# A change to a kernel

A Trainium2 kernel in raw Bass. Each change is traced through the code before it is run; then its result is given, and at the end why.

## The inputs

From the reference program:

~~~python
kernel_name = 'mk_macaron_d2_jaxref_r8_8a33c1'
~~~

The reference program's inputs, by name, type and shape:

~~~text
L0_attn_x: float32 [4, 512, 128]
L0_attn_in_proj_w: float32 [512, 128]
L0_attn_conv_w: float32 [256, 1, 4]
L0_attn_conv_b: float32 [256]
L0_attn_x_proj_w: float32 [33, 256]
L0_attn_dt_proj_w: float32 [256, 1]
L0_attn_dt_proj_b: float32 [256]
L0_attn_A_log: float32 [256, 16]
L0_attn_D: float32 [256]
L0_attn_out_proj_w: float32 [128, 256]
L0_ffn_w1_w: float32 [512, 128]
L0_ffn_w1_s: float32 [512]
L0_ffn_w2_w: float32 [512, 128]
L0_ffn_w2_s: float32 [512]
L0_ffn_h1_w: float32 [512, 512]
L0_ffn_h1_s: float32 [512]
L0_ffn_h2_w: float32 [512, 512]
L0_ffn_h2_s: float32 [512]
L0_ffn_w3_w: float32 [128, 512]
L0_ffn_w3_s: float32 [128]
L1_attn_Wq: float32 [128, 1024]
L1_attn_bq: float32 [1024]
L1_attn_Wkv: float32 [128, 256]
L1_attn_bkv: float32 [256]
L1_attn_Wo: float32 [1024, 128]
L1_ffn_gate_w: float32 [64, 128]
L1_ffn_gate_bias: float32 [64]
L1_ffn_Wg: float32 [64, 88, 128]
L1_ffn_Wu: float32 [64, 88, 128]
L1_ffn_Wd: float32 [64, 128, 88]
L1_ffn_Sg: float32 [176, 128]
L1_ffn_Su: float32 [176, 128]
L1_ffn_Sd: float32 [128, 176]
~~~

## The kernel

This version passes the check below. Parts that the changes do not touch are left out, as marked.

~~~python
from contextlib import ExitStack
import numpy as np
import concourse.bass as bass
from concourse import mybir
P = 128
T = 512
NB = 4
NT = T * NB
HID = 512
HC = HID // P
DS = 16
MC = 2
HEADS = 8
E, I = 64, 88
NG = 8
CH = E * I // P
PAIRS = CH // 2
NTT = NT // P
EPS = 1e-5
MASKED = 1e30
GONE = -3e38
F32 = mybir.dt.float32
F32R = mybir.dt.float32r
# ... lines 24 to 29 stand in the diff
NCOL = 75
R_GB, R_BV, NROW = 0, 64, 192
K_ID, K_MASK, K_PE, K_TIE, K_ID64, K_ID32, NCONST = 0, 128, 256, 768, 832, 896, 928
W_G, W_U, W_H1, W_H2, W_3, NW = 0, 512, 1024, 3072, 5120, 5632
M_IN, M_X, M_OUT, NM = 0, 512, 578, 834
A_Q, A_K, A_V, A_O, NA = 0, 1024, 1152, 1280, 2304
S_R, S_G, S_U, NS = 0, 64, 240, 416
def program(nc, d):
    ctx = ExitStack()
    with ctx:
        def keeper(stack):
            return lambda name, shape, dt=F32: stack.enter_context(nc.sbuf_tensor(name, shape, dt))
        def sem(name):
            return ctx.enter_context(nc.semaphore(name))
        sb = keeper(ctx)
        x = sb("x", [P, NT])
        with ExitStack() as s:
            m_h = keeper(s)("m_h", [P, 4, T])
            m_hc = keeper(s)("m_hc", [P, 4, T])
        xn_hi = sb("xn_hi", [P, NT], F32R)
        xn_lo = sb("xn_lo", [P, NT], F32R)
        ln_c = sb("ln_c", [P, NT])
        ln_t = sb("ln_t", [P, NT])
        cols = sb("cols", [P, NCOL])
        rows = sb("rows", [P, NROW])
        const = sb("const", [P, NCONST])
        mean_w = sb("mean_w", [P, P])
        rstd = sb("rstd", [P, NTT])
        unused = sb("unused", [P, 24])
        w3_half = sb("w3_half", [P, 1])
        neg_a = sb("neg_a", [P, MC * DS])
        with ExitStack() as layer:
            lb = keeper(layer)
            wh, wl = lb("wh", [P, NW], F32R), lb("wl", [P, NW], F32R)
            with ExitStack() as s:
                fb = keeper(s)
                w_raw = fb("w_raw", [P, NW])
                f_s = fb("f_s", [P, HC, T])
                f_h = fb("f_h", [P, HC, T])
                hid_hi = fb("hid_hi", [P, 3, HC, T], F32R)
                hid_lo = fb("hid_lo", [P, 3, HC, T], F32R)
            with ExitStack() as s:
                fb = keeper(s)
                m_raw = fb("m_raw", [P, 2 * T])
                dt_b = m_raw[:, :].rearrange("p (m t) -> p m t", m=MC)
# ... lines 75 to 82 stand in the diff
                du = fb("du", [P, MC, NT])
# ... lines 84 to 90 stand in the diff
            ah, al = lb("ah", [P, NA], F32R), lb("al", [P, NA], F32R)
            sh, sl = lb("sh", [P, NS], F32R), lb("sl", [P, NS], F32R)
            sd_h, sd_l = lb("sd_h", [I, 2, P], F32R), lb("sd_l", [I, 2, P], F32R)
            with ExitStack() as s:
                fb = keeper(s)
                a_raw = fb("a_raw", [P, NA])
                e_raw = fb("e_raw", [P, 2, 4, P])
                eh, el = fb("eh", [P, 2, 4, P], F32R), fb("el", [P, 2, 3, P], F32R)
                rwt = fb("rwt", [P, NT], F32R)
                s_raw = fb("s_raw", [P, NS])
                sd_raw = fb("sd_raw", [I, 2, P])
                r_s = fb("r_s", [P, NTT, E])
                r_c = fb("r_c", [P, NTT, E])
                r_t = fb("r_t", [P, NTT * E])
                r_u = fb("r_u", [P, NTT * E])
                r_small = fb("r_small", [P, 4, NTT * NG])
                rw_cat = fb("rw_cat", [P, NTT, 2, E])
                e_s = fb("e_s", [P, 4, T])
                e_p = fb("e_p", [P, 2, T])
                e_h = fb("e_h", [P, 4, T])
                e_hi = fb("e_hi", [P, 4, T], F32R)
                e_lo = fb("e_lo", [P, 4, T], F32R)
            with ExitStack() as s:
                fb = keeper(s)
                xb_hi, xb_lo = fb("xb_hi", [P, T], F32R), fb("xb_lo", [P, T], F32R)
                k_hi, k_lo = fb("k_hi", [P, T], F32R), fb("k_lo", [P, T], F32R)
# ... lines 117 to 127 left out
        ps = ctx.enter_context(nc.psum_tensor("ps", [P, 8, T], F32))
        ident = const[:, K_ID:K_ID + P]
# ... lines 130 to 133 left out
        w_split = sem("w_split")
        w_hi_c = sem("w_hi_c")
        w_split_c = sem("w_split_c")
        stored = sem("stored")
        phase_end = sem("phase_end")
        a_in, a_hi, a_lo = sem("a_in"), sem("a_hi"), sem("a_lo")
        class Signals:
            def __init__(self, sems, base):
                self.sems, self.base = sems, base
            def __getitem__(self, name):
                return self.sems[name]
            def __call__(self, name, n):
                return self.sems[name], self.base[name] + n
        def group(tag, counts, runs):
            sems = {n: sem(f"{tag}_{n}") for n in counts}
            primed.extend(sems.values())
            return [Signals(sems, {n: 1 + k * c for n, c in counts.items()}) for k in range(runs)]
        primed, primed_all = [], sem("primed_all")
        TILES = 2 * NB + CH * NB
        ROUTE_STEPS = 25
        LN = group("ln", dict.fromkeys("mean centred squared var dev inv diag spread normed xn_hi xn_lo".split(), NB), 6)
        F1, F2 = group("ffn", {"gate": 4 * NB, "up": 4 * NB, "silu": 4 * NB, "hidden": 4 * NB, "mid": 8 * NB, "gelu": 8 * NB,
                               "hid_hi": 12 * NB, "hid_lo": 12 * NB, "out": NB, "x_new": NB}, 2)
        E1, E2 = group("moe", {"raw_in0": 32 * PAIRS, "raw_in1": 32 * PAIRS, "small_in": 32, "small_hi": 2, "small_lo": 2,
                               "logits": 2, "scores": 2, "route": ROUTE_STEPS, "routed": 2, "rw_t": 4, "rwt": 4,
                               "spread": CH * NB, "w_hi": 2 * CH, "w_lo": 2 * CH, "x_new": NB}
# ... lines 160 to 167 stand in the diff
        block = ctx.enter_context(nc.Block())
        def end_phase(eng):
            eng.drain().then_inc(phase_end, 1)
        def start_phase(eng, k):
            eng.wait_ge(phase_end, 4 * k)
        def cut(b):
            return slice(b * T, (b + 1) * T)
        def mm3(pe, out, w_hi, w_lo, x_hi, x_lo, start, stop):
            pe.matmul(out, w_hi, x_hi, start=start, stop=False, skip_group_check=True)
            pe.matmul(out, w_hi, x_lo, start=False, stop=False, skip_group_check=True)
            return pe.matmul(out, w_lo, x_hi, start=False, stop=stop, skip_group_check=True)
        def split_hi(act, hi, full):
            return act.activation(hi, full, ACT.Identity)
        def split_lo(eng, lo, full, hi):
            return eng.tensor_tensor(lo, full, hi.bitcast(F32), ALU.subtract)
        loads = []
        def load_table(act, function):
            act.activation(unused[:, len(loads):len(loads) + 1], cols[:, C_EPS:C_EPS + 1], function)
            loads.append(function)
        def ln_pe(pe, L, between=lambda b: None):
            def mean(b):
                pe.matmul(ps[:, b, :], mean_w[:, :], x[:, cut(b)], start=True, stop=True).then_inc(L["mean"], 1)
            def var(b):
                pe.wait_ge(*L("squared", b + 1))
                for t in range(4):
# ... lines 193 to 215 left out
        def ln_dve(dve, L, between=lambda step: None):
# ... lines 217 to 219 left out
            def diagonal(b):
# ... lines 221 to 224 left out
                dve.scalar_tensor_tensor(ln_t[:, cut(b)].rearrange("p (t n) -> p t n", t=4), ident.unsqueeze(1).broadcast_to([P, 4, P]),
                                         float(P), r.unsqueeze(2).broadcast_to([P, 4, P]), ALU.mult, ALU.mult).then_inc(L["diag"], 1)
            def normalise(b):
                dve.wait_ge(*L("spread", b + 1))
                dve.tensor_tensor(ln_c[:, cut(b)], ln_c[:, cut(b)], ps[:, 4 + b, :], ALU.mult).then_inc(L["normed"], 1)
# ... lines 230 to 275 left out
        def one_mean(pe, L, blk, bank=MEAN_BANK):
            pe.matmul(ps[:, bank, :], mean_w[:, :], x[:, blk], start=True, stop=True).then_inc(L["mean"], 1)
        def one_var(pe, L, b, bank=VAR_BANK):
# ... lines 279 to 282 left out
        def one_spread(pe, L, b, bank=SPREAD_BANK):
            pe.wait_ge(*L("diag", b + 1))
            pe.matmul(ps[:, bank, :], mean_w[:, :], one_t, start=True, stop=True).then_inc(L["spread"], 1)
        def one_centre(dve, L, b, blk, bank=MEAN_BANK):
# ... lines 287 to 289 left out
        def one_diagonal(dve, L, b):
# ... lines 291 to 293 left out
            dve.scalar_tensor_tensor(one_t.rearrange("p (t n) -> p t n", t=4), ident.unsqueeze(1).broadcast_to([P, 4, P]),
                                     float(P), one_r.unsqueeze(2).broadcast_to([P, 4, P]), ALU.mult, ALU.mult).then_inc(L["diag"], 1)
        def one_normalise(dve, L, b, bank=SPREAD_BANK):
            dve.wait_ge(*L("spread", b + 1))
            dve.tensor_tensor(one_c, one_c, ps[:, bank, :], ALU.mult).then_inc(L["normed"], 1)
# ... lines 299 to 301 left out
        def one_deviation(act, L, b, bank=VAR_BANK):
# ... lines 303 to 320 left out
        def ffn_blocks(eng, block_):
            block_(0, cut(0), None, cut(1))
            with eng.Fori(1, NB - 1) as i:
                block_(i, bass.ds(i * T, T), bass.ds((i - 1) * T, T), bass.ds((i + 1) * T, T))
            block_(NB - 1, cut(NB - 1), cut(NB - 2), None)
        def ffn_pe(pe, S, L, N):
# ... lines 327 to 337 left out
            def block_(i, blk, before, following):
                for o in range(HC):
                    u = slice(W_U + o * P, W_U + (o + 1) * P)
                    if before is not None and o == 3:
                        pe.wait_ge(*S("x_new", i))
# ... lines 343 to 366 left out
                for k in range(HC):
# ... lines 368 to 370 left out
                    if following is not None and k < HC - 1:
                        if k == 0:
                            pe.wait_ge(*L("xn_lo", i + 2))
                        gate(following, k)
# ... lines 375 to 380 left out
        def ffn_act(act, S, N):
            def block_(i, blk, before, following):
# ... lines 383 to 398 left out
        def ffn_dve(dve, S, N):
            def split(i, layer_, o):
                q = 4 * layer_ + o
                dve.tensor_copy(hid_hi[:, layer_, o, :], f_h[:, o, :]).then_inc(S["hid_hi"], 1)
                dve.wait_ge(*S("hid_hi", 12 * i + q + 1))
                split_lo(dve, hid_lo[:, layer_, o, :], f_h[:, o, :], hid_hi[:, layer_, o, :]).then_inc(S["hid_lo"], 1)
            def block_(i, blk, before, following):
                for o in range(HC):
                    dve.wait_ge(*S("up", 4 * i + o + 1))
                    dve.wait_ge(*S("silu", 4 * i + o + 1))
                    dve.scalar_tensor_tensor(f_h[:, o, :], ps[:, 4 + o, :], cols[:, C_W2 + o:C_W2 + o + 1], f_s[:, o, :],
                                             ALU.mult, ALU.mult).then_inc(S["hidden"], 1)
                    dve.wait_ge(*S("hidden", 4 * i + o + 1))
                    split(i, 0, o)
                    if before is not None and o == 0:
                        one_centre(dve, N, i - 1, before)
                if before is not None:
                    one_diagonal(dve, N, i - 1)
                    one_normalise(dve, N, i - 1)
                for layer_ in (1, 2):
                    for o in range(HC):
                        dve.wait_ge(*S("gelu", 8 * i + 4 * (layer_ - 1) + o + 1))
                        split(i, layer_, o)
                dve.wait_ge(*S("out", i + 1))
                dve.scalar_tensor_tensor(x[:, blk], ps[:, 3, :], w3_half[:, :], x[:, blk], ALU.mult, ALU.add).then_inc(S["x_new"], 1)
            ffn_blocks(dve, block_)
        def ffn_pool(pool, N):
            with pool.Fori(0, NB - 1) as i:
# ... lines 427 to 433 stand in the diff
        def scan_blocks(eng, item, finish):
            for q in range(HEAD):
                item(0, cut(0), q, False)
            with eng.Fori(0, NB - 1) as i:
                blk, following = bass.ds(i * T, T), bass.ds((i + 1) * T, T)
                for q in range(HEAD, ITEMS):
                    item(i, blk, q, False)
                for q in range(HEAD):
                    item(i + 1, following, q, False)
                    finish(i, blk, q)
            for q in range(HEAD, ITEMS):
                item(NB - 1, cut(NB - 1), q, True)
            for q in range(HEAD):
                finish(NB - 1, cut(NB - 1), q)
        def mix_pe(pe, L):
            def in_proj(i, blk):
                after(pe, "conv", 6 * i)
                after(pe, "sz", 2 * i)
                for o in range(2 * MC):
                    w = slice(M_IN + o * P, M_IN + (o + 1) * P)
                    mm3(pe, ps[:, o, :], mh[:, w], ml[:, w], xn_hi[:, blk], xn_lo[:, blk], True, True)\
                        .then_inc(M["inproj"] if o < MC else M["zproj"], 1)
            def x_proj(i):
                for m in range(MC):
# ... lines 458 to 463 stand in the diff
                    last = mm3(pe, ps[:, 5, :], dtw_hi[:, m, :], dtw_lo[:, m, :], g_hi[:, m, :], g_lo[:, m, :], m == 0, m == MC - 1)
                last.then_inc(M["bcdt"], 1)
            one_mean(pe, L, cut(LAST))
            pe.wait_ge(*M("w_lo", 1))
            in_proj(0, cut(0))
            one_var(pe, L, LAST)
            one_spread(pe, L, LAST)
            pe.wait_ge(*M("dt_w", 2))
            pe.wait_ge(*L("xn_lo", NB))
            with pe.Fori(0, NB - 1) as i:
                in_proj(i + 1, bass.ds((i + 1) * T, T))
                x_proj(i)
            x_proj(NB - 1)
# ... lines 477 to 485 stand in the diff
                if q + SPREAD_AHEAD < ITEMS:
# ... lines 487 to 496 stand in the diff
                pe.matmul(ps[:, 4 + m, :], ident, m_hc[:, q % DEEP, :], start=(n == 0), stop=(n == DS - 1),
                          skip_group_check=True).then_inc(M["y_sum"], 1)
            def finish(i, blk, q):
                if q == 4:
                    after(pe, "x_new", i)
                    for m in range(MC):
                        pe.wait_ge(*M("g_lo", 2 * i + m + 1))
                        w = slice(M_OUT + m * P, M_OUT + (m + 1) * P)
                        last = mm3(pe, ps[:, 6, :], mh[:, w], ml[:, w], g_hi[:, m, :], g_lo[:, m, :], m == 0, m == MC - 1)
                    last.then_inc(M["out"], 1)
            pe.wait_ge(*M("sel_set", 1))
            pe.wait_ge(*M("bc_zero", 1))
# ... lines 509 to 518 stand in the diff
                for m in range(MC):
                    act.wait_ge(*M("inproj", 2 * i + m + 1))
                    after(act, "xc", 2 * (i - 1) + m + 1)
                    act.activation(m_y[:, m, :], ps[:, m, :], ACT.Identity, scale=cols[:, C_CONV + 4 * m + 3:C_CONV + 4 * m + 4],
                                   bias=cols[:, C_CB + m:C_CB + m + 1]).then_inc(M["biased"], 1)
            def silus(i, blk, out, name, source, done, count):
                for m in range(MC):
# ... lines 526 to 535 stand in the diff
                                   bias=cols[:, C_DTB + m:C_DTB + m + 1]).then_inc(M["v"], 1)
            load_table(act, ACT.Silu)
# ... lines 538 to 550 stand in the diff
                act.activation(du[:, :, cut(b)], du[:, :, cut(b)], ACT.Exp).then_inc(M["e"], 1)
            for b in range(NB):
                act.wait_ge(*M("e", b + 1))
                act.activation(du[:, :, cut(b)], du[:, :, cut(b)], ACT.Ln, bias=1.0).then_inc(M["ln"], 1)
            act.wait_ge(*M("aexp", 2))
            def item(i, blk, q, last):
                n, m = q // MC, q % MC
                if q == 0:
                    act.wait_ge(*M("dt_b", i + 1))
# ... lines 560 to 569 stand in the diff
                    for m in range(MC):
                        act.wait_ge(*M("gated", 2 * i + m + 1))
                        split_hi(act, g_hi[:, m, :], m_y[:, m, :]).then_inc(M["g_hi"], 1)
            scan_blocks(act, item, finish)
        def mix_dve(dve):
            dve.wait_ge(*M("w_lo", 1))
            for half, (src, dst) in enumerate(((mh, dtw_hi), (ml, dtw_lo))):
                v = src[:, M_X:M_X + 66].rearrange("p (m c) -> p m c", m=MC)[:, :, 0:1].bitcast(F32)
                dve.tensor_copy(dst[:, :, :], v.broadcast_to([P, MC, P])).then_inc(M["dt_w"], 1)
            def conv(i):
                for m in range(MC):
                    dve.wait_ge(*M("biased", 2 * i + m + 1))
                    for s_, j in enumerate((2, 1, 0)):
                        back = 3 - j
                        after(dve, "conv", 6 * i + 3 * m + s_)
                        dve.scalar_tensor_tensor(m_y[:, m, back:T], ps[:, m, 0:T - back], cols[:, C_CONV + 4 * m + j:C_CONV + 4 * m + j + 1],
                                                 m_y[:, m, back:T], ALU.mult, ALU.add).then_inc(M["conv"], 1)
            def split(i, blk):
                for m in range(MC):
                    dve.wait_ge(*M("xc", 2 * i + m + 1))
                    after(dve, "bcdt", i)
                    dve.tensor_copy(g_hi[:, m, :], xc[:, m, blk]).then_inc(M["xc_hi"], 1)
                    dve.wait_ge(*M("xc_hi", 2 * i + m + 1))
                    split_lo(dve, g_lo[:, m, :], xc[:, m, blk], g_hi[:, m, :]).then_inc(M["xc_lo"], 1)
            def after_proj(i, blk):
                dve.wait_ge(*M("bc_hi", i + 1))
                split_lo(dve, bc[2 * DS:4 * DS, blk], ps[0:2 * DS, 4, :], bc[0:2 * DS, blk]).then_inc(M["bc_lo"], 1)
                dve.wait_ge(*M("v", 2 * i + 2))
                dve.scalar_tensor_tensor(du[:, :, blk], dt[:, :, blk], -1.0, dt[:, :, blk], ALU.mult, ALU.min).then_inc(M["nabs"], 1)
            conv(0)
            with dve.Fori(0, NB - 1) as i:
                blk = bass.ds(i * T, T)
                split(i, blk)
                conv(i + 1)
                after_proj(i, blk)
            split(NB - 1, cut(NB - 1))
            after_proj(NB - 1, cut(NB - 1))
            dve.wait_ge(*M("aexp", 1))
            dve.tensor_scalar(neg_a[:, :], neg_a[:, :], -1.0, None, ALU.mult).then_inc(M["aexp"], 1)
            def dt_copy(i, blk):
                dve.tensor_copy(dt_b, dt[:, :, blk]).then_inc(M["dt_b"], 1)
            def softplus_end(b):
                dve.wait_ge(*M("ln", b + 1))
                dve.scalar_tensor_tensor(dt[:, :, cut(b)], dt[:, :, cut(b)], 0.0, du[:, :, cut(b)], ALU.max, ALU.add).then_inc(M["dt"], 1)
            def dt_times_xc(b):
                dve.wait_ge(*M("dt", b + 1))
                dve.tensor_tensor(du[:, :, cut(b)], dt[:, :, cut(b)], xc[:, :, cut(b)], ALU.mult).then_inc(M["du"], 1)
            softplus_end(0)
            dve.wait_ge(*M("dt", 1))
            dt_copy(0, cut(0))
            dt_times_xc(0)
            def input_term(i, blk, q):
                n, m = q // MC, q % MC
                bank = ps[:, B_BANKS[q % DEEP], :]
                dve.wait_ge(*M("b_spread", 32 * i + q + 1))
                dve.tensor_tensor(bank, du[:, m, blk], bank, ALU.mult).then_inc(M["db"], 1)
            def item(i, blk, q, last):
                following = bass.ds((i + 1) * T, T)
                if q == ITEMS - 2 and not last:
                    dve.wait_ge(*M("da", 32 * i + ITEMS))
                    dt_copy(i + 1, following)
                if q + 1 < ITEMS:
                    input_term(i, blk, q + 1)
                elif not last:
                    input_term(i + 1, following, 0)
                dve.wait_ge(*M("da", 32 * i + q + 1))
                dve.wait_ge(*M("db", 32 * i + q + 1))
                after(dve, "hc", 32 * i + q + 1 - DEEP)
                dve.tensor_tensor_scan(m_h[:, q % DEEP, :], m_da[:, q % DEEP, :], ps[:, B_BANKS[q % DEEP], :], 0.0,
                                       ALU.mult, ALU.add).then_inc(M["h"], 1)
                if isinstance(i, int) and i == 0 and q < HEAD:
                    if q % 2 == 0 and q // 2 + 1 < NB:
                        softplus_end(q // 2 + 1)
                    if q % 2 == 1 and q // 2 + 1 < NB:
                        dt_times_xc(q // 2 + 1)
                    if q == HEAD - 1:
                        dve.wait_ge(*M("du", NB))
            def finish(i, blk, q):
                if q == 1:
                    for m in range(MC):
                        dve.wait_ge(*M("y_sum", 32 * i + 31 + m))
                        dve.scalar_tensor_tensor(m_y[:, m, :], xc[:, m, blk], cols[:, C_D + m:C_D + m + 1], ps[:, 4 + m, :],
                                                 ALU.mult, ALU.add).then_inc(M["ylin"], 1)
                if q == 2:
                    for m in range(MC):
                        dve.wait_ge(*M("ylin", 2 * i + m + 1))
                        dve.tensor_tensor(m_y[:, m, :], m_y[:, m, :], sz[:, m, blk], ALU.mult).then_inc(M["gated"], 1)
                if q == 4:
                    for m in range(MC):
                        dve.wait_ge(*M("g_hi", 2 * i + m + 1))
                        split_lo(dve, g_lo[:, m, :], m_y[:, m, :], g_hi[:, m, :]).then_inc(M["g_lo"], 1)
                if q == 7:
                    dve.wait_ge(*M("out", i + 1))
                    dve.tensor_tensor(x[:, blk], x[:, blk], ps[:, 6, :], ALU.add).then_inc(M["x_new"], 1)
            dve.wait_ge(*M("du", 1))
# ... lines 665 to 680 stand in the diff
        def moe_pe(pe, S, L, last_block):
            def logits(b):
                if S is E1 and b == 0:
                    pe.wait_ge(*S("small_lo", 1))
                if not last_block and b == 0:
                    pe.wait_ge(*L("centred", NB))
                pe.wait_ge(*L("xn_lo", b + 1))
                for t in range(4 * b, 4 * b + 4):
                    tt = slice(t * P, (t + 1) * P)
                    r = slice(S_R, S_R + E)
                    out = ps[:, t // 8, (t % 8) * E:(t % 8 + 1) * E]
                    pe.matmul(out, xn_hi[:, tt], sh[:, r], start=True, stop=False, skip_group_check=True)
                    pe.matmul(out, xn_hi[:, tt], sl[:, r], start=False, stop=False, skip_group_check=True)
                    last = pe.matmul(out, xn_lo[:, tt], sh[:, r], start=False, stop=True, skip_group_check=True)
                if b % 2 == 1:
                    last.then_inc(S["logits"], 1)
            if last_block:
                one_mean(pe, L, cut(LAST))
                logits(0)
                one_var(pe, L, LAST)
                logits(1)
                one_spread(pe, L, LAST)
            else:
                ln_pe(pe, L, logits)
            logits(2)
            logits(3)
# ... lines 707 to 709 left out
            def gate_up(t, gh, gl, uh, ul, b, rows_):
                pe.wait_ge(*S("silu", t))
                mm3(pe, ps[0:rows_, 4, :], gh, gl, xn_hi[:, cut(b)], xn_lo[:, cut(b)], True, True).then_inc(S["gate"], 1)
                pe.wait_ge(*S("gated", t))
# ... lines 714 to 762 left out
            with pe.Fori(0, PAIRS - 1) as i:
# ... lines 764 to 770 left out
        def moe_act(act, S):
            act.wait_ge(*S("small_in", 32))
            act.activation(sh[:, :], s_raw[:, :], ACT.Identity).then_inc(S["small_hi"], 1)
            act.activation(sd_h[:, :, :], sd_raw[:, :, :], ACT.Identity).then_inc(S["small_hi"], 1)
        def moe_act_tiles(act, S, attention):
# ... lines 776 to 780 left out
            def gate_up_high(i, c, read):
                act.wait_ge(*S(f"raw_in{c}", 32 * i + 32))
                act.wait_ge(*S("spread", read))
                act.activation(eh[:, c, 1:4, :], e_raw[:, c, 1:4, :], ACT.Identity).then_inc(S["w_hi"], 1)
            def down_high(i, c, read):
                act.wait_ge(*S("down", read))
                act.activation(eh[:, c, 0, :], e_raw[:, c, 0, :], ACT.Identity).then_inc(S["w_hi"], 1)
            def silu(t, buf, rows_):
                act.wait_ge(*S("gate", t + 1))
                if not (isinstance(t, int) and t < 4):
                    act.wait_ge(*S("gated", t - 3))
                act.activation(e_s[0:rows_, buf, :], ps[0:rows_, 4, :], ACT.Silu).then_inc(S["silu"], 1)
            def high(t, buf, rows_):
                act.wait_ge(*S("gated" if rows_ == I else "weighted", t + 1))
# ... lines 795 to 808 left out
            for g in range(4):
                act.wait_ge(*S("rw_t", g + 1))
                act.activation(rwt[:, cut(g)], ps[:, 6 + g % 2, :], ACT.Identity).then_inc(S["rwt"], 1)
# ... lines 812 to 825 left out
            with act.Fori(0, PAIRS - 1) as i:
# ... lines 827 to 833 left out
        def moe_pool_tiles(pool, S, attention):
# ... lines 835 to 861 left out
            with pool.Fori(0, PAIRS - 1) as i:
                pair(i, False)
            pair(PAIRS - 1, True)
        def moe_dve(dve, S):
            def shared_gate(t):
# ... lines 867 to 870 left out
                dve.tensor_tensor(e_h[0:I, t % 4, :], e_s[0:I, t % 4, :], ps[0:I, 5, :], ALU.mult).then_inc(S["gated"], 1)
# ... lines 872 to 887 left out
            bias = rows[:, R_GB:R_GB + E].unsqueeze(1).broadcast_to([P, NTT, E])
# ... lines 889 to 901 left out
            one = [s_.unsqueeze(2) for s_ in small]
# ... lines 903 to 908 left out
            other = g3.unsqueeze(2).broadcast_to([P, NTT, NG, NG])
            own = g3.unsqueeze(3).broadcast_to([P, NTT, NG, NG])
            t4 = r_t[:, :].rearrange("p (t g k) -> p t g k", g=NG, k=NG)
            tie = const[:, K_TIE:K_TIE + E].unsqueeze(1).broadcast_to([P, NTT, E])
# ... lines 913 to 915 left out
            step(dve.scalar_tensor_tensor(u3, t3, 0.0, tie, ALU.is_equal, ALU.mult))
# ... lines 917 to 919 left out
            step(dve.tensor_tensor(c8, c8, small[1].unsqueeze(2).broadcast_to([P, NGT, 8]), ALU.mult))
# ... lines 921 to 928 left out
            step(dve.scalar_tensor_tensor(u3, t3, GONE, r_s[:, :, :], ALU.is_equal, ALU.mult))
# ... lines 930 to 933 left out
            step(dve.scalar_tensor_tensor(t3, u3, 2.5, total.unsqueeze(2).broadcast_to([P, NTT, E]), ALU.mult, ALU.mult))
# ... lines 935 to 938 left out
            def gate(t, buf, rows_):
# ... lines 940 to 942 left out
                dve.tensor_tensor(e_p[0:rows_, buf % 2, :], e_s[0:rows_, buf, :], ps[0:rows_, 5, :], ALU.mult).then_inc(S["gated"], 1)
                dve.wait_ge(*S("gated", t + 1))
                dve.wait_ge(*S("h_lo", t - 3))
            with dve.Fori(0, PAIRS) as i:
                for j in range(PER):
# ... lines 948 to 950 left out
                    dve.tensor_tensor(e_h[:, j % 4, :], e_p[:, j % 2, :], ps[:, 6 + j % 2, :], ALU.mult).then_inc(S["weighted"], 1)
            for b in range(NB):
                dve.wait_ge(*S("down", SHARED + PER * (PAIRS - 1) + NB + b + 1))
                dve.scalar_tensor_tensor(x[:, cut(b)], ps[:, b, :], 0.5, x[:, cut(b)], ALU.mult, ALU.add).then_inc(S["x_new"], 1)
        def moe_load_small(sp, S):
            sp.dma_start(s_raw[:, :], d["l1_small"]).then_inc(S["small_in"], 16)
            sp.dma_start(sd_raw[:, :, :], d["sd"]).then_inc(S["small_in"], 16)
        def moe_load(sp, S):
            def chunk(i, c):
                sp.dma_start(e_raw[:, c, 0:3, :], d["experts"][bass.ds(2 * i + c, 1)].rearrange("a p k n -> p (a k) n"))\
                    .then_inc(S[f"raw_in{c}"], 16)
                sp.dma_start(e_raw[:, c, 3, :], d["pick"][bass.ds(2 * i + c, 1)].rearrange("a p n -> p (a n)"))\
# ... lines 963 to 965 left out
            with sp.Fori(0, PAIRS - 1) as i:
                for c in range(2):
                    sp.wait_ge(*S("w_lo", 4 * i + 2 * c + 2))
# ... lines 969 to 985 left out
        def att_pe(pe, L):
# ... lines 987 to 1052 left out
            def out_proj(i, h):
                pe.wait_ge(*A("o_lo", 8 * i + h + 1))
                if h == 0:
                    pe.wait_ge(*A("x_new", i))
# ... lines 1057 to 1059 left out
            def heads(i, last):
                blk, following = bass.ds(i * T, T), bass.ds((i + 1) * T, T)
                for h in range(HEADS):
# ... lines 1063 to 1067 left out
                    elif h == HEADS - 2 and not last:
                        k_proj(i + 1, following)
                    elif not last:
                        q_proj(i + 1, following, 0)
# ... lines 1072 to 1078 left out
                if not last:
                    q_proj(i + 1, following, 1)
# ... lines 1081 to 1098 left out
            with pe.Fori(0, NB - 1) as i:
                heads(i, False)
            heads(NB - 1, True)
        def att_act(act):
# ... lines 1103 to 1106 left out
            def v_high(i):
                act.wait_ge(*A("v32", i + 1))
                act.wait_ge(*A("o", 8 * i))
                act.activation(v_hi[:, :, :].rearrange("p t n -> p (t n)"), kv32[:, 1, :], ACT.Identity).then_inc(A["v_hi"], 1)
# ... lines 1111 to 1123 left out
            def output(i, h):
# ... lines 1125 to 1127 left out
                act.activation(o32[:, :], ps[:, 6, :], ACT.Identity).then_inc(A["o32"], 1)
# ... lines 1129 to 1131 left out
            def heads(i, last):
                for h in range(HEADS):
# ... lines 1134 to 1136 left out
                    for unit, (_, part, n, _) in enumerate(PT_UNITS):
                        act.wait_ge(*A("pt", 3 * (8 * i + h) + unit + 1))
                        act.wait_ge(*A("o", 8 * i + h))
                        act.activation(pt_hi[:, part, 0:n], pt_psum(unit), ACT.Identity).then_inc(A["pt_hi"], 1)
                    if h < HEADS - 2:
                        q_high(i, h + 2)
                    elif h == HEADS - 1 and not last:
# ... lines 1144 to 1155 left out
            with act.Fori(0, NB - 1) as i:
                heads(i, False)
            heads(NB - 1, True)
        def att_dve(dve, L):
            dve.tensor_copy(idr[:, :], ident).then_inc(A["mask"], 1)
            dve.tensor_copy(maskr[:, :], const[:, K_MASK:K_MASK + P]).then_inc(A["mask"], 1)
            pe_t = const[:, K_PE:K_PE + T]
            dve.tensor_scalar(k_add[:, :], pe_t, cols[:, C_BK:C_BK + 1], -SCALE, ALU.add, ALU.mult).then_inc(A["k_add"], 1)
            dve.wait_ge(*A("k_add", 1))
            def k_full(i):
                dve.wait_ge(*A("kp", i + 1))
                dve.wait_ge(*A("k_lo", i))
                dve.scalar_tensor_tensor(kv32[:, 0, :], ps[:, 5, :], -SCALE, k_add[:, :], ALU.mult, ALU.add).then_inc(A["k32"], 1)
            def v_full(i):
                dve.wait_ge(*A("vp", i + 1))
                dve.wait_ge(*A("v_lo", i))
                dve.tensor_tensor(kv32[:, 1, :].rearrange("p (t n) -> p t n", t=4), ps[:, 0, :].rearrange("p (t n) -> p t n", t=4),
                                  rows[:, R_BV:R_BV + P].unsqueeze(1).broadcast_to([P, 4, P]), ALU.add).then_inc(A["v32"], 1)
# ... lines 1174 to 1184 left out
            def normalise(i, h):
                g = 8 * i + h
                for half, tiles in enumerate(((3, 2), (0, 1))):
# ... lines 1188 to 1191 left out
                    for r in tiles:
                        n = P * (r + 1)
                        dve.tensor_scalar(p32[:, r, 0:n], p32[:, r, 0:n], st[:, h % 2, 2, r:r + 1], None, ALU.mult).then_inc(A["pn"], 1)
            def heads(i, last):
                blk = bass.ds(i * T, T) if not last else cut(i)
                for h in range(HEADS):
# ... lines 1198 to 1200 left out
                    elif h == HEADS - 2 and not last:
                        k_full(i + 1)
                    elif not last:
# ... lines 1204 to 1214 left out
                dve.tensor_tensor(x[:, blk], x[:, blk], ps[:, 7, :], ALU.add).then_inc(A["x_new"], 1)
# ... lines 1216 to 1220 left out
            with dve.Fori(0, NB - 1) as i:
                heads(i, False)
            heads(NB - 1, True)
        def att_pool(pool):
# ... lines 1225 to 1237 left out
            def heads(i, last):
                for h in range(HEADS):
# ... lines 1240 to 1243 left out
                    elif h == HEADS - 1 and not last:
                        k_low(i + 1)
                        q_low(i + 1, 0)
                    if h == 1 and not last:
                        pool.wait_ge(*A("vp", i + 1))
                        pool.tensor_copy(xb_hi[:, :], xn_hi[:, bass.ds((i + 1) * T, T)].bitcast(F32)).then_inc(A["xb_hi"], 1)
                    if h == 3 and not last:
                        pool.tensor_copy(xb_lo[:, :], xn_lo[:, bass.ds((i + 1) * T, T)].bitcast(F32)).then_inc(A["xb_lo"], 1)
                o_low(i, HEADS - 1)
                if not last:
                    v_low(i + 1)
                    q_low(i + 1, 1)
            k_low(0)
            q_low(0, 0)
            v_low(0)
            q_low(0, 1)
            with pool.Fori(0, NB - 1) as i:
                heads(i, False)
            heads(NB - 1, True)
        FFN_CUTS = (W_G, W_H1, W_H2, NW)
        @block.sync
        def _(sp):
            sp.dma_start(x[:, 0:T], d["x"][:, 0:T]).then_inc(loaded, 16)
            sp.dma_start(cols[:, :], d["cols"]).then_inc(loaded, 16)
            sp.dma_start(const[:, 0:P], d["const"][:, 0:P]).then_inc(loaded, 16)
            sp.dma_start(x[:, T:NT], d["x"][:, T:NT]).then_inc(loaded, 16)
            for k in range(3):
                w = slice(FFN_CUTS[k], FFN_CUTS[k + 1])
                sp.dma_start(w_raw[:, w], d["ffn"][:, w]).then_inc(ffn_in[k], 16)
            sp.dma_start(const[:, P:NCONST], d["const"][:, P:NCONST]).then_inc(loaded_late, 16)
            sp.dma_start(rows[:, :], d["rows"]).then_inc(loaded_late, 16)
# ... lines 1275 to 1280 stand in the diff
            sp.dma_start(a_raw[:, :], d["attn"]).then_inc(a_in, 16)
            moe_load(sp, E1)
            start_phase(sp, 5)
            moe_load(sp, E2)
            for b in range(NB):
                sp.wait_ge(*E2("x_new", b + 1))
                sp.dma_start(d["out"][:, cut(b)], x[:, cut(b)]).then_inc(stored, 16)
            sp.wait_ge(stored, 16 * NB)
        @block.tensor
        def _(pe):
            pe.wait_ge(primed_all, 1)
            pe.wait_ge(ones_set, 1)
            pe.wait_ge(loaded, 64)
            ffn_pe(pe, F1, LN[0], LN[1])
            end_phase(pe)
            start_phase(pe, 1)
            mix_pe(pe, LN[1])
            end_phase(pe)
            start_phase(pe, 2)
            ffn_pe(pe, F2, LN[2], LN[3])
            end_phase(pe)
            start_phase(pe, 3)
            moe_pe(pe, E1, LN[3], True)
            end_phase(pe)
            start_phase(pe, 4)
# ... lines 1306 to 1350 left out
        def _(dve):
# ... lines 1352 to 1354 left out
            dve.tensor_scalar(w3_half[:, :], cols[:, C_W3:C_W3 + 1], 0.5, None, ALU.mult).then_inc(ones_set, 1)
# ... lines 1356 to 1391 left out
        def _(pool):
# ... lines 1393 to 1406 left out
            pool.memset(bc[4 * DS:P, :].bitcast(F32), 0.0).then_inc(M["bc_zero"], 1)
            pool.wait_ge(*M("bc_zero", 1))
# ... lines 1409 to 1428 left out
def constants():
# ... lines 1430 to 1439 left out
    k[:2 * 2 * DS, K_ID32:K_ID32 + 2 * DS] = p[:2 * 2 * DS, None] % 32 == np.arange(2 * DS)[None, :]
# ... lines 1441 to 1443 left out
def kernel(**a):
# ... lines 1445 to 1447 left out
    f, m, t, r = "L0_ffn_", "L0_attn_", "L1_attn_", "L1_ffn_"
    def chunks(w):
        return w.reshape(-1, P, w.shape[-1]).transpose(1, 0, 2).reshape(P, -1)
    def column(v):
        return v.reshape(-1, P).T
    arrays = {
        "x": a[m + "x"].reshape(NT, P).T,
        "ffn": np.concatenate([a[f + "w1_w"].T, a[f + "w2_w"].T, chunks(a[f + "h1_w"].T), chunks(a[f + "h2_w"].T),
                               chunks(a[f + "w3_w"].T)], axis=1),
        "mixer": np.concatenate([a[m + "in_proj_w"].T, chunks(a[m + "x_proj_w"].T), chunks(a[m + "out_proj_w"].T)], axis=1),
        "attn": np.concatenate([a[t + "Wq"], a[t + "Wkv"], chunks(a[t + "Wo"])], axis=1),
        "l1_small": np.concatenate([a[r + "gate_w"].T, a[r + "Sg"].T, a[r + "Su"].T], axis=1),
        "sd": a[r + "Sd"].T.reshape(2, I, P).transpose(1, 0, 2),
        "experts": np.stack([a[r + "Wd"].transpose(0, 2, 1).reshape(CH, P, P),
                             a[r + "Wg"].reshape(CH, P, P).transpose(0, 2, 1),
                             a[r + "Wu"].reshape(CH, P, P).transpose(0, 2, 1)], axis=2),
        "cols": np.concatenate(
            [column(a[f + n]) for n in ("w1_s", "w2_s", "h1_s", "h2_s", "w3_s")]
            + [a[m + "conv_w"].reshape(MC, P, 4).transpose(1, 0, 2).reshape(P, -1), column(a[m + "conv_b"]),
               column(a[m + "dt_proj_w"].reshape(-1)), column(a[m + "dt_proj_b"]), column(a[m + "D"]),
               a[m + "A_log"].reshape(MC, P, DS).transpose(1, 0, 2).reshape(P, -1),
               column(a[t + "bq"]), column(a[t + "bkv"][:P]), np.zeros((P, 1), np.float32)], axis=1),
        "rows": np.concatenate([np.broadcast_to(a[r + "gate_bias"], (P, E)), np.broadcast_to(a[t + "bkv"][P:], (P, P))], axis=1),
    }
    arrays["const"], arrays["pick"] = constants()
# ... lines 1473 to 1478 stand in the diff
    return np.ascontiguousarray(got.T).reshape(NB, T, P)
~~~

## The check

Each version is built for the chip and then run in the instruction-level simulator with its race detector on. The run must end, and the outputs must be finite and agree with the reference within bounds. A version can fail by a data race, a semaphore race, a deadlock, NaN or inf, wrong values, a read of memory that it has not written, or a refusal by the build. The simulator fills memory that was never written with NaN and refuses most reads of bytes that still belong to an earlier tile.

## Change 1, to the kernel above

~~~diff
--- before.py
+++ after.py
@@ -24,6 +24,7 @@
 ACT = mybir.ActivationFunctionType
 ALU = mybir.AluOpType
 AX = mybir.AxisListType.X
+C_RING = 4
 C_W1, C_W2, C_H1, C_H2, C_W3 = 0, 4, 8, 12, 16
 C_CONV, C_CB, C_DTW, C_DTB, C_D = 17, 25, 27, 29, 31
 C_ALOG, C_BQ, C_BK, C_EPS = 33, 65, 73, 74
@@ -75,8 +76,9 @@
                 mh, ml = fb("mh", [P, NM], F32R), fb("ml", [P, NM], F32R)
                 dtw_hi = fb("dtw_hi", [P, MC, P], F32R)
                 dtw_lo = fb("dtw_lo", [P, MC, P], F32R)
-                sel_bc = fb("sel_bc", [P, 2 * DS, P], F32R)
+                sel_bc = fb("sel_bc", [P, DS, P], F32R)
                 bc = fb("bc", [P, NT], F32R)
+                bc_f = fb("bc_f", [2 * DS, 2, T])
                 xc = fb("xc", [P, MC, NT])
                 sz = fb("sz", [P, MC, NT])
                 dt = fb("dt", [P, MC, NT])
@@ -84,7 +86,7 @@
                 g_hi = fb("g_hi", [P, MC, T], F32R)
                 g_lo = fb("g_lo", [P, MC, T], F32R)
                 m_y = fb("m_y", [P, MC, T])
-                m_c = fb("m_c", [P, 2, T])
+                m_c = fb("m_c", [P, C_RING, T])
                 m_da = ln_t[:, :].rearrange("p (k t) -> p k t", k=4)
         with ExitStack() as layer:
             lb = keeper(layer)
@@ -160,8 +162,8 @@
                        | dict.fromkeys("gate up silu gated weighted h_hi h_lo down".split(), TILES), 2)
         M, = group("mix", dict.fromkeys((
             "raw_in w_hi w_lo dt_w sel_set inproj zproj biased conv xc sz xc_hi xc_lo bcdt "
-            "bc_hi bc_lo v nabs e ln dt du b_spread c_spread da db h c_copy hc y_sum ylin "
-            "gated g_hi g_lo out x_new aexp bc_zero dt_b").split(), 0), 1)
+            "bc_hi bc_lo bc_full v nabs e ln dt du b_spread da db h hc y_sum ylin "
+            "gated g_hi g_lo out x_new aexp bc_zero dt_b c_out c_in0 c_in1 c_in2 c_in3").split(), 0), 1)
         A, = group("att", dict.fromkeys((
             "mask k_add xb_hi xb_lo kp vp k32 k_hi k_lo v32 v_hi v_lo qp q32 q_hi q_lo s "
             "min p inv pn pt pt_hi pt_lo o o32 o_hi o_lo y x_new").split(), 0), 1)
@@ -427,7 +429,7 @@
                 one_low(pool, N, i, bass.ds(i * T, T))
         ITEMS, HEAD = DS * MC, 8
         DEEP = 4
-        B_BANKS, C_BANK, SPREAD_AHEAD = (0, 1, 3, 7), 2, 3
+        B_BANKS, SPREAD_AHEAD = (0, 1, 3, 7), 3
         def after(eng, name, n):
             if not isinstance(n, int) or n > 0:
                 eng.wait_ge(*M(name, n))
@@ -458,6 +460,7 @@
                     pe.wait_ge(*M("xc_lo", 2 * i + m + 1))
                     if m == 0:
                         after(pe, "bc_lo", i)
+                        after(pe, "bc_full", i)
                         after(pe, "v", 2 * i)
                     w = slice(M_X + 33 * m + 1, M_X + 33 * m + 33)
                     mm3(pe, ps[0:2 * DS, 4, :], mh[:, w], ml[:, w], g_hi[:, m, :], g_lo[:, m, :], m == 0, m == MC - 1)
@@ -477,9 +480,6 @@
             def spread_b(i, blk, q):
                 after(pe, "h", 32 * i + q + 1 - DEEP)
                 pe.matmul(ps[:, B_BANKS[q % DEEP], :], sel_bc[:, q // MC, :], bc[:, blk], start=True, stop=True).then_inc(M["b_spread"], 1)
-            def spread_c(i, blk, n):
-                after(pe, "c_copy", 16 * i + n)
-                pe.matmul(ps[:, C_BANK, :], sel_bc[:, DS + n, :], bc[:, blk], start=True, stop=True).then_inc(M["c_spread"], 1)
             def item(i, blk, q, last):
                 n, m = q // MC, q % MC
                 following = bass.ds((i + 1) * T, T)
@@ -487,10 +487,6 @@
                     spread_b(i, blk, q + SPREAD_AHEAD)
                 elif not last:
                     spread_b(i + 1, following, q + SPREAD_AHEAD - ITEMS)
-                if m == 0 and n + 1 < DS:
-                    spread_c(i, blk, n + 1)
-                elif m == 0 and not last:
-                    spread_c(i + 1, following, 0)
                 if n == 0:
                     after(pe, "ylin", 2 * i + m - 1)
                 pe.wait_ge(*M("hc", 32 * i + q + 1))
@@ -509,10 +505,10 @@
             pe.wait_ge(*M("conv", 6 * NB))
             pe.wait_ge(*M("sz", 2 * NB))
             pe.wait_ge(*M("bc_lo", NB))
+            pe.wait_ge(*M("bc_full", NB))
             pe.wait_ge(*M("v", 2 * NB))
             for q in range(SPREAD_AHEAD):
                 spread_b(0, cut(0), q)
-            spread_c(0, cut(0), 0)
             scan_blocks(pe, item, finish)
         def mix_act(act):
             def before_conv(i):
@@ -526,10 +522,12 @@
                     act.wait_ge(*M(done, count * (i * MC + m + 1)))
                     act.wait_ge(phase_end, 4)
                     act.activation(out[:, m, blk], source[:, m, :], ACT.Silu).then_inc(M[name], 1)
-            def after_proj(i, blk):
+            def after_proj(i, blk, slot):
                 act.wait_ge(*M("bcdt", i + 1))
                 act.wait_ge(phase_end, 4)
                 act.activation(bc[0:2 * DS, blk], ps[0:2 * DS, 4, :], ACT.Identity).then_inc(M["bc_hi"], 1)
+                after(act, "c_out", 16 * (i - 1))
+                act.activation(bc_f[:, slot, :], ps[0:2 * DS, 4, :], ACT.Identity).then_inc(M["bc_full"], 1)
                 for m in range(MC):
                     act.wait_ge(phase_end, 4)
                     act.activation(dt[:, m, blk], ps[:, 5, :], ACT.Identity, scale=cols[:, C_DTW + m:C_DTW + m + 1],
@@ -538,13 +536,13 @@
             before_conv(0)
             silus(0, cut(0), sz, "sz", ps[:, MC:2 * MC, :], "zproj", 1)
             silus(0, cut(0), xc, "xc", m_y, "conv", 3)
-            with act.Fori(0, NB - 1) as i:
-                blk, following = bass.ds(i * T, T), bass.ds((i + 1) * T, T)
+            for i in range(NB - 1):
+                blk, following = cut(i), cut(i + 1)
                 before_conv(i + 1)
                 silus(i + 1, following, sz, "sz", ps[:, MC:2 * MC, :], "zproj", 1)
-                after_proj(i, blk)
+                after_proj(i, blk, i % 2)
                 silus(i + 1, following, xc, "xc", m_y, "conv", 3)
-            after_proj(NB - 1, cut(NB - 1))
+            after_proj(NB - 1, cut(NB - 1), 1)
             act.activation(neg_a[:, :], cols[:, C_ALOG:C_ALOG + MC * DS], ACT.Exp).then_inc(M["aexp"], 1)
             for b in range(NB):
                 act.wait_ge(*M("nabs", b + 1))
@@ -560,10 +558,6 @@
                 after(act, "h", 32 * i + q + 1 - DEEP)
                 act.activation(m_da[:, q % DEEP, :], dt_b[:, m, :], ACT.Exp,
                                scale=neg_a[:, m * DS + n:m * DS + n + 1]).then_inc(M["da"], 1)
-                if m == 1:
-                    act.wait_ge(*M("c_spread", 16 * i + n + 1))
-                    after(act, "hc", 32 * i + 2 * n - 2)
-                    act.activation(m_c[:, n % 2, :], ps[:, C_BANK, :], ACT.Identity).then_inc(M["c_copy"], 1)
             def finish(i, blk, q):
                 if q == 3:
                     after(act, "out", i)
@@ -665,16 +659,27 @@
             input_term(0, cut(0), 0)
             scan_blocks(dve, item, finish)
         def mix_pool(pool):
-            pool.tensor_copy(sel_bc[:, :, :], const[:, K_ID32:K_ID32 + 2 * DS].unsqueeze(2).broadcast_to([P, 2 * DS, P]))\
+            pool.tensor_copy(sel_bc[:, :, :], const[:, K_ID32:K_ID32 + DS].unsqueeze(2).broadcast_to([P, DS, P]))\
                 .then_inc(M["sel_set"], 1)
             def item(i, blk, q, last):
                 n = q // MC
                 pool.wait_ge(*M("h", 32 * i + q + 1))
                 if q % MC == 0:
-                    pool.wait_ge(*M("c_copy", 16 * i + n + 1))
+                    pool.wait_ge(*M(f"c_in{n % C_RING}", 16 * (DS // C_RING * i + n // C_RING + 1)))
                 after(pool, "y_sum", 32 * i + q + 1 - DEEP)
-                pool.tensor_tensor(m_hc[:, q % DEEP, :], m_h[:, q % DEEP, :], m_c[:, n % 2, :], ALU.mult).then_inc(M["hc"], 1)
+                pool.tensor_tensor(m_hc[:, q % DEEP, :], m_h[:, q % DEEP, :], m_c[:, n % C_RING, :], ALU.mult).then_inc(M["hc"], 1)
             scan_blocks(pool, item, lambda i, blk, q: None)
+        def mix_load_c(sp):
+            c_rows = d["c_rows"]
+            for b in range(NB):
+                sp.wait_ge(*M("bc_full", b + 1))
+                sp.dma_start(c_rows[:, cut(b)], bc_f[DS:2 * DS, b % 2, :]).then_inc(M["c_out"], 16)
+            for b in range(NB):
+                sp.wait_ge(*M("c_out", 16 * (b + 1)))
+                for n in range(DS):
+                    if DS * b + n >= C_RING:
+                        sp.wait_ge(*M("hc", MC * (DS * b + n + 1 - C_RING)))
+                    sp.dma_start(m_c[:, n % C_RING, :], c_rows[n:n + 1, cut(b)].broadcast_to([P, T])).then_inc(M[f"c_in{n % C_RING}"], 16)
         SHARED = 2 * NB
         PER = 2 * NB
         AHEAD = 3
@@ -1275,6 +1280,7 @@
             sp.wait_ge(primed_all, 1)
             sp.wait_ge(w_split, 4)
             sp.dma_start(m_raw[:, 0:NM], d["mixer"]).then_inc(M["raw_in"], 16)
+            mix_load_c(sp)
             start_phase(sp, 2)
             moe_load_small(sp, E1)
             start_phase(sp, 3)
@@ -1473,6 +1479,7 @@
     arrays = {f"in_{k}": np.ascontiguousarray(v) for k, v in arrays.items()}
     nc = bacc.Bacc("TRN2", target_bir_lowering=False, num_devices=1)
     d = {k[3:]: nc.dram_tensor(k, v.shape, F32, kind="ExternalInput").ap() for k, v in arrays.items()}
+    d["c_rows"] = nc.dram_tensor("c_rows", (DS, NT), F32).ap()
     d["out"] = nc.dram_tensor("out", (P, NT), F32, kind="ExternalOutput").ap()
     program(nc, d)
     got = run_bass_kernel_spmd(nc, [arrays], core_ids=[0]).results[0]["out"]
~~~

### Trace

1. The hunks in order.
- `C_RING = 4` is new.
- `sel_bc` shrinks from `[P, 32, P]` to `[P, 16, P]`, and `bc_f [32, 2, T]` F32 is new.
- `m_c` grows from 2 to 4 slots.
- Semaphores `c_spread` and `c_copy` go. `bc_full`, `c_out` and `c_in0..3` come.
- `C_BANK` (bank 2) goes.
- PE `x_proj` gains a `bc_full` wait. `spread_c` and its calls go, and a `bc_full` NB wait is added before the scan.
- ACT `after_proj` gains a `slot` argument, a `c_out` wait and a copy of bank 4 to `bc_f`. Its block loop becomes a Python loop, and the `m_c` copy goes.
- Pool builds 16 selectors, waits `c_in{n%4}` and reads `m_c[:, n%4]`.
- SP gains `mix_load_c`: `bc_f` to DRAM `c_rows`, then rows broadcast into `m_c`.
- The host adds the DRAM tensor `c_rows` (16, NT).

2. Space. `sel_bc` loses 16*128*4 = 8192 B per partition. `bc_f` adds 2*512*4 = 4096 B and `m_c` adds 2*512*4 = 4096 B. The net change is 0, so the end of the mixer region does not move. Semaphores: a net +4, giving 43 in the mix group. With 11, 10, 23 and 28 in the other groups the total stays below the 256 on the core, of which some are reserved.

3. Shifted addresses. `bc` moves down 8192 B, and `xc` up to `m_y` move down 4096 B. Does anything write them before the FFN phase ends? `mh`, `ml` and `dtw` come before `sel_bc` and do not move. ACT writes `xc`, `sz`, `bc`, `dt` after `act.wait_ge(phase_end, 4)`, and `bc_f` comes after the same wait in `after_proj`. `m_y` waits for `inproj`, which PE raises after `start_phase(pe, 1)`. The place of the `bc_zero` memset among pool's calls is partly left out. Before the change `bc` began at about 4096 + 6672 + 2048 + 16384 = 29200, inside `f_s` (22528 to 30720), so a memset during the FFN would already have collided there. `m_c` is written by SP only after `bc_full` values, which follow the phase wait.

4. Which rows hold C? The old `sel_bc[:, DS + n, :]` selected partitions with p % 32 == 16 + n, that is, hi and lo of output row 16 + n. The new DMA reads `bc_f[DS:2 * DS, b % 2, :]`, rows 16 to 31, unsplit. B still uses columns 0 to 15 of `K_ID32`. The values agree. ACT reads PSUM and writes fp32 SBUF, which is legal. Both DMA sides are SBUF or DRAM, and the source may repeat by broadcast.

5. PSUM bank 4. ACT now reads it twice. The next `x_proj` writes it after `after(pe, "bc_full", i)`. The y sums in banks 4 and 5 begin after `bc_full` NB and `v` 2*NB. Bank 2 has no scan user left. Those accesses are ordered.

6. The `m_c` ring. Number the rows j = 16b + n. j = 0..3 are issued at once into slots 0..3. j = 4 waits `hc` 2*(4+1-4) = 2, which with the primed 1 is 3: both pool items of n = 0 are done. j = 17 (b = 1, n = 1) waits 2*14 = 28, the items through row 13, and slot 1 was last used by row 13. j = 63 waits 2*60 = 120, through row 59, slot 3. Each matches.

7. Pool's counts. For i = 0, n = 4 it waits `c_in0` at 16*(0+1+1) = 32. For i = 1, n = 0 it waits 16*(4+0+1) = 80, the fifth load of slot 0. For i = 3, n = 15 it waits `c_in3` 16*(12+3+1) = 256, the sixteenth. Can two loads on one `c_in` be in flight together? Row j + 4 is issued only after `hc` of row j, and pool raised that after waiting for the load of row j. So each `c_in` has one load outstanding.

8. Could SP stall the others? `mix_load_c` follows the `raw_in` load. It needs `bc_full`, which ACT raises from `bcdt`. ACT's `c_out` wait at i = 2 needs transfers 0 and 1 at most, both issued after `bc_full` 1 and 2, already raised. Pool needs `c_in`, and SP needs `hc` of rows already loaded. No cycle appears. SP's later start for phase 2 comes after 64 rows are issued, and the last wait is `hc` 120, reached by pool without it.

9. Now `c_out`, one semaphore for four DMAs. SP runs `sp.wait_ge(*M("bc_full", b + 1))` and `sp.dma_start(... bc_f[DS:2 * DS, b % 2, :]).then_inc(M["c_out"], 16)`. Nothing in that loop waits for `c_out`. ACT for block 0 calls `after(act, "c_out", -16)`, skipped. Block 1 calls it with 0, skipped. So transfer 0 can still be running when block 1 raises `bc_full` to 2 (plus the primed 1) and transfer 1 is issued.

10. Block 2: ACT waits `c_out` >= 1 + 16 = 17, then overwrites `bc_f` slot 0, which transfer 0 reads. Outstanding: transfers 0 and 1, each adding 16 in pieces from up to 16 engines. The source has 16 partitions and the destination 16 rows, so k = 16. The Trainium skill's DMA page (why a DMA increments by 16) says that two DMAs in flight on one semaphore can let a wait for the first one's total pass on the second's early increments. It also says that completion is not FIFO per issuing engine. For example, 12 from transfer 0 and 4 from transfer 1 give 17 with the primed 1.

11. Does any other line close it? PE's `after(pe, "bc_full", i)` orders bank 4, not the DMA. No other wait names `c_out` before ACT's. Block 3 has the same shape: wait 33 with transfers 1 and 2 both possibly running.

12. SP's second loop. `sp.wait_ge(*M("c_out", 16))` comes after all four transfers are issued. Transfers 0 and 1 are covered only as far as ACT's waits at blocks 2 and 3 covered them; 2 and 3 may both be running when the wait for 48 (b = 2) is reached. That wait too can be met by either. The b = 3 wait for 64 needs all and is sound.

13. Compare the printed uses: `loaded` is awaited by PE at 64 with its four loads, `small_in` at its full 32, the FFN loads have `ffn_in[k]` each, and `c_in` is split by slot. Only `c_out` has an intermediate threshold with a later DMA in flight.

14. Weighing. Space, counts of `c_in`, PSUM order, rows and progress all close. The fault is `c_out`: at ACT's block 2 the wait for 17 can be met by increments of different transfers. It is met first there, with a possible overwrite of `bc_f` as its consequence. The values would probably come out right under ordinary timing, so the forecast is the race detector reporting a semaphore race. The residual doubt is whether the detector treats DMAs of one queue as ordered.

Verdict before the run: it fails with a semaphore race (chance of passing: 24 in 100).

### Result

The version failed with a data race.

~~~text
PsumBankConflict: PSUM bank conflict (core 0): DVE READ(ps) and the earlier Activation READ(ps) both use PSUM bank 4, partitions 0-31, and nothing orders them: the earlier instruction is Activation instruction #97 and engine DVE is only synchronized with Activation instructions through #96.
Prior Instruction I-4381 : ACT Activation out=[dt.float32@bc_f_set:[[1024, 32], [1, 512]]] in=[dt.float32@ps_set+2048:[[4096, 32], [1, 512]], 0, 1, 0] func=ActivationFunctionType.Identity  update:S[mix_bc_full]++1
Current Instruction I-6487 : DVE TensorTensor out=[dt.float32r@bc_set:R[DVE_tmp_6494][[2048, 32], [1, 512]]] in=[dt.float32@ps_set+2048:[[4096, 32], [1, 512]], dt.float32@bc_set:R[DVE_tmp_6488][[2048, 32], [1, 512]]] op=AluOpType.subtract  update:S[mix_bc_lo]++1
~~~

## Trying a fix

The message pairs ACT I-4381, the new copy of bank 4 into `bc_f` that raises `bc_full`, with DVE I-6487, the `bc_lo` subtraction in `after_proj`. Both read partitions 0-31 of bank 4. DVE waits only for `bc_hi`, raised by Activation #96; the added copy is #97, so the two reads may overlap. Step 5 ordered PE against the copy but not DVE. The repair must hold DVE until `bc_full` for the same block; its place is beside the `bc_hi` wait. The same slip, a new access without an ordering wait, stands in `mix_load_c`: transfer b + 1 may add to `c_out` while the waits for transfer b's total are open, as steps 9 to 12 found. SP must wait for 16 * b before issuing transfer b.

~~~diff
--- before.py
+++ after.py
@@ -588,4 +588,5 @@
             def after_proj(i, blk):
                 dve.wait_ge(*M("bc_hi", i + 1))
+                dve.wait_ge(*M("bc_full", i + 1))
                 split_lo(dve, bc[2 * DS:4 * DS, blk], ps[0:2 * DS, 4, :], bc[0:2 * DS, blk]).then_inc(M["bc_lo"], 1)
                 dve.wait_ge(*M("v", 2 * i + 2))
@@ -674,4 +675,5 @@
             for b in range(NB):
                 sp.wait_ge(*M("bc_full", b + 1))
+                sp.wait_ge(*M("c_out", 16 * b))
                 sp.dma_start(c_rows[:, cut(b)], bc_f[DS:2 * DS, b % 2, :]).then_inc(M["c_out"], 16)
             for b in range(NB):
~~~

DVE now reads bank 4 after both ACT reads. Each `c_out` transfer is issued after all earlier increments, so thresholds 17, 33, 49 and 65 name complete transfers. The wait at b = 0 needs only the primed 1. ACT's block 2 needs transfer 0 and block 3 transfer 1, neither of which needs a later `bc_full`, so no cycle appears. Space is unchanged. The remaining risk is a hidden fault in the broadcast loads, the moved addresses or a left-out line. Chance of passing: 83 in 100.

The patched version passed the check.

The pass confirms that the two waits together suffice in the simulator; the patched version was not run on a chip. The `bc_full` wait cures the reported fault. No run reported the `c_out` race, and none tested its hunk alone. "The repair must hold DVE until `bc_full`" is too strong: an ACT wait for this block's `bc_lo` before the new copy would also order the two reads. "SP must wait for 16 * b" is too strong as well: one `c_out` semaphore per `bc_f` slot would also do. The chosen wait gives up the overlap of successive `c_out` transfers.

## Why change 1 failed

The rule that decides the case stands in the Trainium skill's PSUM page: two engines may not access one bank × 32-partition quadrant at once, and reads against reads count. Before the change the instruction that raises `bc_hi` was the only read of bank 4 in ACT's `after_proj`, so DVE's wait covered it.

For `c_out` the rule is that an increment which a wait does not count must be ordered after that wait or after the increments it counts. SP's wait supplies the second.

A chip would be harmed if the reads overlap: the page measured `PSUM_COLLISION` and mostly wrong data for ScalarE and VectorE reads on one bank and quadrant.

The trace in hindsight. Step 5 went wrong. It said "ACT now reads it twice", checked only the next PE writers, and closed with "Those accesses are ordered". The other reader, DVE's `split_lo` in `after_proj`, was never set beside the new read.

Step 14 repeats "PSUM order" as closed and ranks `c_out` first. The bank conflict can occur in block 0, while ACT's first `c_out` wait comes in block 2.

The hazard of steps 9 to 12 follows from the code, but no run confirms or refutes it: the first run stopped at the bank conflict, and the patched version already has SP's wait.

Step 2 miscounts the attention group: its string holds 30 names, not 28. The conclusion on semaphores still stands.

To carry over. When a change adds a PSUM access on one engine, list every access by the other engines to that bank and quadrant, readers included. Check that each is ordered before or after the new access. A wait that the instruction in front of the new one already satisfies does not order it.
